# A change to a kernel

A Trainium2 kernel in raw Bass. Each change is traced through the code before it is run; then its result is given, and at the end why.

## The inputs

The reference program's inputs, by name, type and shape:

~~~text
x: float32 [128, 32, 512]
cond_128: float32 [128, 128]
fside_S_0: float32 [32]
L0_cond_weight: float32 [32, 8, 9]
L0_cond_c_weight: float32 [32, 128]
L0_ffn_base_W: float32 [512, 512]
L0_ffn_base_b: float32 [512]
L0_ffn_router_W: float32 [15, 512]
L0_ffn_router_b: float32 [15]
L0_ffn_A: float32 [8, 16, 512]
L0_ffn_B: float32 [8, 512, 16]
L0_ffn_expert_map: int32 [15]
~~~

## The kernel

This version passes the check below. Lines that stand in the diff are not repeated here, as marked.

~~~python
from contextlib import ExitStack
import concourse.bass as bass
from concourse import mybir
F32 = mybir.dt.float32
F32R = mybir.dt.float32r
I32 = mybir.dt.int32
ALU = mybir.AluOpType
ACT = mybir.ActivationFunctionType
AX_X = mybir.AxisListType.X
P = 128
N, C, L = 128, 32, 512
TAPS, GROUPS, PAD = 9, 4, 4
E, R = 8, 16
ROUTES = 2 * E - 1
TOP = E
LORA_SCALE = 32.0 / 16.0
# ... lines 17 to 26 stand in the diff
def build(nc, x_blocks, x_rows, conv_w, cond_t, cond_w, conv_b, base_w, base_b, down_w, router_b,
          up_w, expert_map, out):
    ctx = ExitStack()
    with ctx:
        def sb(name, shape, dt=F32):
            return ctx.enter_context(nc.sbuf_tensor(name, shape, dt))
        def pb(name, shape):
# ... lines 34 to 50 stand in the diff
        up_lo = sb("up_lo", [P, L], F32R)
        map_i = sb("map_i", [P, ROUTES], I32)
# ... lines 53 to 63 stand in the diff
        exps = [sb(f"exps{i}", [P, ROUTES]) for i in range(2)]
        total = [sb(f"total{i}", [P, 1]) for i in range(2)]
        inv = [sb(f"inv{i}", [P, 1]) for i in range(2)]
        rest = [sb(f"rest{i}", [P, ROUTES]) for i in range(2)]
        chosen = [sb(f"chosen{i}", [P, ROUTES]) for i in range(2)]
        weight = [sb(f"weight{i}", [P, ROUTES]) for i in range(2)]
        spread = [sb(f"spread{i}", [P, E, ROUTES]) for i in range(2)]
        expert_w = [sb(f"expert_w{i}", [P, E]) for i in range(2)]
# ... lines 72 to 82 stand in the diff
        down_in = sem("down_in")
# ... lines 84 to 93 stand in the diff
        up_lo_ready = sem("up_lo_ready")
# ... lines 95 to 105 stand in the diff
        logits_ready = sem("logits_ready")
        top_ready = sem("top_ready")
        shifted_ready = sem("shifted_ready")
        exps_ready = sem("exps_ready")
        inv_ready = sem("inv_ready")
        rest_ready = sem("rest_ready")
        chosen_ready = sem("chosen_ready")
        weight_ready = sem("weight_ready")
        spread_ready = sem("spread_ready")
        expert_w_ready = sem("expert_w_ready")
        hw_ready = sem("hw_ready")
        hwt_done = sem("hwt_done")
        hw_hi_ready = sem("hw_hi_ready")
        hw_lo_ready = sem("hw_lo_ready")
# ... lines 120 to 159 stand in the diff
                        .then_inc(stored[(k - 1) % XRING], 16)
                if up_to_tile(t, TILES - 3):
# ... lines 162 to 168 stand in the diff
                .then_inc(stored[(TILES - 1) % XRING], 16)
            for i in range(XRING):
# ... lines 171 to 212 stand in the diff
        def _(pool):
            nc.gpsimd.memset(ident[:, :], 0.0).then_inc(ident_zeroed, 1)
            pool.wait_ge(ident_zeroed, 1)
# ... lines 216 to 289 stand in the diff
                nc.tensor.matmul(out_ps[k % 2][:, :], hw_hi[k % 2][:, :], up_lo[:, :],
                                 start=False, stop=False)
                pe.wait_ge(hw_lo_ready, t + 1)
                nc.tensor.matmul(out_ps[k % 2][:, :], hw_lo[k % 2][:, :], up_hi[:, :],
                                 start=False, stop=True).then_inc(out_done, 1)
# ... lines 295 to 316 stand in the diff
                nc.vector.tensor_tensor(xr[k][:, :], out_ps[k % 2][:, :], xr[k][:, :], ALU.add)\
                    .then_inc(out_added, 1)
            def add_router_b(t, k):
# ... lines 320 to 325 stand in the diff
                dve.wait_ge(top_ready, t + 1)
                nc.vector.tensor_scalar(shifted[i][:, :], logits[i][:, :], top[i][:, 0:1], None,
                                        ALU.subtract).then_inc(shifted_ready, 1)
                nc.vector.match_replace(rest[i][:, :], top[i][:, :], logits[i][:, :], LOWEST)\
                    .then_inc(rest_ready, 1)
                dve.wait_ge(rest_ready, t + 1)
                nc.vector.tensor_tensor(chosen[i][:, :], rest[i][:, :], logits[i][:, :],
                                        ALU.not_equal).then_inc(chosen_ready, 1)
                dve.wait_ge(exps_ready, t + 1)
                nc.vector.reciprocal(inv[i][:, :], total[i][:, :]).then_inc(inv_ready, 1)
                dve.wait_ge(chosen_ready, t + 1)
                dve.wait_ge(inv_ready, t + 1)
                nc.vector.scalar_tensor_tensor(out=weight[i][:, :], in0=exps[i][:, :],
                                               scalar=inv[i][:, 0:1], in1=chosen[i][:, :],
                                               op0=ALU.mult, op1=ALU.mult).then_inc(weight_ready, 1)
                dve.wait_ge(weight_ready, t + 1)
                nc.vector.tensor_tensor(spread[i][:, :, :], is_expert[:, :, :],
                                        weight[i][:, :].unsqueeze(1).to_broadcast([P, E, ROUTES]),
                                        ALU.mult).then_inc(spread_ready, 1)
# ... lines 345 to 386 stand in the diff
           L0_ffn_router_W, L0_ffn_router_b, L0_ffn_A, L0_ffn_B, L0_ffn_expert_map):
# ... lines 388 to 418 stand in the diff
        "router_b": L0_ffn_router_b,
        "up_w": np.asarray(L0_ffn_B).transpose(0, 2, 1).reshape(E * R, L),
        "expert_map": L0_ffn_expert_map,
    }
    nc = bacc.Bacc("TRN2", target_bir_lowering=False, num_devices=1)
    arrays, args = {}, []
    for name, a in given.items():
        a = np.ascontiguousarray(a)
        arrays[name] = a
        args.append(nc.dram_tensor(name, a.shape, mybir.dt.from_np(a.dtype), kind="ExternalInput").ap())
    out = nc.dram_tensor("out", (TILES, P, L), F32, kind="ExternalOutput").ap()
    build(nc, *args, out)
    r = run_bass_kernel_spmd(nc, [arrays], core_ids=[0])
    return r.results[0]["out"].reshape(N, C, L)
~~~

## The check

Each version is built for the chip and then run in the instruction-level simulator with its race detector on. The run must end, and the outputs must be finite and agree with the reference within bounds. A version can fail by a data race, a semaphore race, a deadlock, NaN or inf, wrong values, a read of memory that it has not written, or a refusal by the build. The simulator fills memory that was never written with NaN and refuses most reads of bytes that still belong to an earlier tile. The race detector takes semaphore waits and drains, with what follows from them, as order. Queue order serves between TensorE's matmuls and transposes, except in the row-tile case below; on another engine it does not order a compute instruction's write after an earlier compute instruction's read, whatever the distance. It also counts as data races, when nothing orders them, two engines on one PSUM bank and 32-partition quadrant, reads included; two matmuls from different row tiles of one tiling mode into one bank and quadrant; and two Pool instructions in which different Q7 cores both read or both write the same 16 partitions, the cores being counted from each operand's start partition. A wait on an engine's compute instruction covers its earlier compute instructions. Most reads of SBUF or PSUM bytes last written under another tensor's name are refused, padding included.

## Change 1, to the kernel above

~~~diff
--- before.py
+++ after.py
@@ -17,10 +17,14 @@
 LOWEST = -3.0e38
 Q = P // C
 TILES = N // Q
-PH = P // C
-M = L // PH
-BLOCKS = 3
-MP = M + 2
+HALVES = 2
+CH = C // HALVES
+PAIR = 2 * Q
+BP = P // CH
+M = L // BP
+MI = M + 1
+BLOCKS = 2
+RUNS = BP // 2
 HL = E * R + ROUTES
 XRING = 4
 UNROLL = 4
@@ -34,17 +38,18 @@
             return ctx.enter_context(nc.psum_tensor(name, shape, F32))
         def sem(name):
             return ctx.enter_context(nc.semaphore(name))
-        conv_sb = sb("conv_sb", [P, BLOCKS, PH * C])
+        conv_sb = sb("conv_sb", [P, HALVES, BLOCKS, P])
+        conv_hi = sb("conv_hi", [P, HALVES, BLOCKS, P], F32R)
+        conv_lo = sb("conv_lo", [P, HALVES, BLOCKS, P], F32R)
         cond_t_sb = sb("cond_t_sb", [P, N])
-        cond_w_sb = sb("cond_w_sb", [P, C])
-        conv_b_sb = sb("conv_b_sb", [P, C])
-        ctx_nc = sb("ctx_nc", [P, C])
-        ctx_all = sb("ctx_all", [P, N * C])
-        base_sb = sb("base_sb", [P, PH, L])
-        base_hi = sb("base_hi", [P, PH, L], F32R)
-        base_lo = sb("base_lo", [P, PH, L], F32R)
+        cond_w_sb = sb("cond_w_sb", [P, HALVES, P])
+        conv_b_sb = sb("conv_b_sb", [P, HALVES])
+        cond_sb = sb("cond_sb", [P, HALVES, N])
+        base_sb = sb("base_sb", [P, RUNS, L])
+        base_hi = sb("base_hi", [P, RUNS, L], F32R)
+        base_lo = sb("base_lo", [P, RUNS, L], F32R)
         base_b_sb = sb("base_b_sb", [P, L])
-        down_sb = sb("down_sb", [P, PH, HL])
+        down_sb = sb("down_sb", [P, RUNS, HL])
         router_b_sb = sb("router_b_sb", [P, ROUTES])
         up_sb = sb("up_sb", [P, L])
         up_hi = sb("up_hi", [P, L], F32R)
@@ -53,11 +58,14 @@
         map_f = sb("map_f", [P, ROUTES])
         is_expert = sb("is_expert", [P, E, ROUTES])
         ident = sb("ident", [P, P])
-        xb = [sb(f"xb{i}", [P, Q, MP]) for i in range(XRING)]
+        x_in = [sb(f"x_in{i}", [P, HALVES, PAIR, MI]) for i in range(2)]
+        x_hi = [sb(f"x_hi{i}", [P, HALVES, PAIR, MI], F32R) for i in range(2)]
+        x_lo = [sb(f"x_lo{i}", [P, HALVES, PAIR, MI], F32R) for i in range(2)]
+        y_rows = [sb(f"y_rows{i}", [P, HALVES, PAIR, M]) for i in range(2)]
         xr = [sb(f"xr{i}", [P, L]) for i in range(XRING)]
-        y = [sb(f"y{i}", [P, PH, Q, C]) for i in range(2)]
-        y_hi = [sb(f"y_hi{i}", [P, PH, P], F32R) for i in range(2)]
-        y_lo = [sb(f"y_lo{i}", [P, PH, P], F32R) for i in range(2)]
+        y = [sb(f"y{i}", [P, RUNS, P]) for i in range(2)]
+        y_hi = [sb(f"y_hi{i}", [P, RUNS, P], F32R) for i in range(2)]
+        y_lo = [sb(f"y_lo{i}", [P, RUNS, P], F32R) for i in range(2)]
         logits = [sb(f"logits{i}", [P, ROUTES]) for i in range(2)]
         top = [sb(f"top{i}", [P, TOP]) for i in range(2)]
         shifted = [sb(f"shifted{i}", [P, ROUTES]) for i in range(2)]
@@ -72,11 +80,12 @@
         hw = [sb(f"hw{i}", [P, E * R]) for i in range(2)]
         hw_hi = [sb(f"hw_hi{i}", [P, P], F32R) for i in range(2)]
         hw_lo = [sb(f"hw_lo{i}", [P, P], F32R) for i in range(2)]
-        conv_ps = [pb(f"conv_ps{i}", [P, Q, PH, C]) for i in range(2)]
+        conv_ps = [pb(f"conv_ps{h}", [P, PAIR, M]) for h in range(HALVES)]
+        turn_ps = pb("turn_ps", [P, Q // 2, HALVES, BP, CH])
         down_ps = [pb(f"down_ps{i}", [P, 512]) for i in range(2)]
-        hwt_ps = [pb(f"hwt_ps{i}", [P, 512]) for i in range(2)]
+        hwt_ps = pb("hwt_ps", [P, 512])
         out_ps = [pb(f"out_ps{i}", [P, L]) for i in range(2)]
-        ctx_ps = hwt_ps[0][:, 0:C]
+        cond_ps = down_ps[1][:, 0:HALVES * N].rearrange("p (h n) -> p h n", h=HALVES)
         conv_w_in = sem("conv_w_in")
         cond_in = sem("cond_in")
         base_in = sem("base_in")
@@ -84,10 +93,10 @@
         up_in = sem("up_in")
         base_b_in = sem("base_b_in")
         router_in = sem("router_in")
-        ctx_summed = sem("ctx_summed")
-        ctx_biased = sem("ctx_biased")
-        ctx_stored = sem("ctx_stored")
-        ctx_in = sem("ctx_in")
+        conv_hi_ready = sem("conv_hi_ready")
+        conv_lo_ready = sem("conv_lo_ready")
+        cond_summed = sem("cond_summed")
+        cond_biased = sem("cond_biased")
         base_hi_ready = sem("base_hi_ready")
         base_lo_ready = sem("base_lo_ready")
         up_hi_ready = sem("up_hi_ready")
@@ -95,11 +104,16 @@
         map_ready = sem("map_ready")
         ident_zeroed = sem("ident_zeroed")
         ident_ready = sem("ident_ready")
-        xb_in = [sem(f"xb_in{i}") for i in range(XRING)]
-        xr_in = [sem(f"xr_in{i}") for i in range(XRING)]
+        x_loaded = [sem(f"x_loaded{i}") for i in range(2)]
+        xr_loaded = [sem(f"xr_loaded{i}") for i in range(XRING)]
         stored = [sem(f"stored{i}") for i in range(XRING)]
+        x_hi_ready = sem("x_hi_ready")
+        x_lo_ready = sem("x_lo_ready")
         conv_done = sem("conv_done")
-        y_ready = sem("y_ready")
+        y_rows_ready = sem("y_rows_ready")
+        turned = sem("turned")
+        y_even_ready = sem("y_even_ready")
+        y_odd_ready = sem("y_odd_ready")
         y_hi_ready = sem("y_hi_ready")
         y_lo_ready = sem("y_lo_ready")
         down_done = sem("down_done")
@@ -120,40 +134,42 @@
         out_done = sem("out_done")
         xr_biased = sem("xr_biased")
         out_added = sem("out_added")
-        ctx_dram = nc.dram_tensor("ctx_dram", (N, C), F32, kind="Internal").ap()
         def each_step(eng, step):
-            for t in range(-1, UNROLL):
-                step(t, t % UNROLL)
-            with eng.Fori(1, TILES // UNROLL - 1) as group:
+            for t in range(-2, UNROLL):
+                step(t, t % UNROLL, t // 2)
+            with eng.Fori(1, TILES // UNROLL - 2) as group:
                 for k in range(UNROLL):
-                    step(group * UNROLL + k, k)
-            for t in range(TILES - UNROLL, TILES):
-                step(t, t % UNROLL)
+                    step(group * UNROLL + k, k, group * (UNROLL // 2) + k // 2)
+            for t in range(TILES - 2 * UNROLL, TILES):
+                step(t, t % UNROLL, t // 2)
         def from_tile(t, least):
             return not isinstance(t, int) or t >= least
         def up_to_tile(t, most):
             return not isinstance(t, int) or t <= most
+        def copy_turned(copy, t, k, j, ready):
+            for low in range(2):
+                src = turn_ps[j * M:(j + 1) * M, :, :, low * RUNS:(low + 1) * RUNS, :]
+                dst = y[k % 2][low * M:(low + 1) * M, :, j * (P // 2):(j + 1) * (P // 2)]
+                copy(dst.rearrange("m r (a o) -> m a r o", o=CH),
+                     src.rearrange("m a h r o -> m (a h) r o")).then_inc(ready, 1)
         block = ctx.enter_context(nc.Block())
         @block.sync
         def _(sync):
-            sync.dma_start(conv_sb[:, :, :], conv_w).then_inc(conv_w_in, 16)
-            sync.dma_start(xb[0][:, :, :], x_blocks[0]).then_inc(xb_in[0], 16)
-            sync.dma_start(down_sb[:, :, :], down_w).then_inc(down_in, 16)
-            for h in range(2):
-                rows = slice(h * PH // 2, (h + 1) * PH // 2)
-                sync.dma_start(base_sb[:, rows, :], base_w[:, rows, :]).then_inc(base_in, 16)
-            sync.dma_start(xb[1][:, :, :], x_blocks[1]).then_inc(xb_in[1], 16)
+            for h in range(HALVES):
+                sync.dma_start(x_in[0][:, h, :, :], x_blocks[0, :, h, :, :]).then_inc(x_loaded[0], 16)
+            for r in range(RUNS):
+                sync.dma_start(base_sb[:, r, :], base_w[:, r, :]).then_inc(base_in, 16)
+            sync.dma_start(x_in[1][:, :, :, :], x_blocks[1]).then_inc(x_loaded[1], 16)
             sync.dma_start(up_sb[:, :], up_w).then_inc(up_in, 16)
-            sync.dma_start(xr[0][:, :], x_rows[0]).then_inc(xr_in[0], 16)
-            for t in range(2, XRING):
-                sync.dma_start(xb[t][:, :, :], x_blocks[t]).then_inc(xb_in[t], 16)
-            sync.dma_start(xr[1][:, :], x_rows[1]).then_inc(xr_in[1], 16)
-            def step(t, k):
+            sync.dma_start(xr[0][:, :], x_rows[0]).then_inc(xr_loaded[0], 16)
+            sync.dma_start(xr[1][:, :], x_rows[1]).then_inc(xr_loaded[1], 16)
+            def step(t, k, p):
+                if k % 2 == 0 and up_to_tile(t, TILES - 10):
+                    sync.wait_ge(x_lo_ready, p + 3)
+                    sync.dma_start(x_in[k // 2][:, :, :, :], x_blocks[p + 4])\
+                        .then_inc(x_loaded[k // 2], 16)
                 if not from_tile(t, 0):
                     return
-                if up_to_tile(t, TILES - 1 - XRING):
-                    sync.wait_ge(conv_done, t + 1)
-                    sync.dma_start(xb[k][:, :, :], x_blocks[t + XRING]).then_inc(xb_in[k], 16)
                 if from_tile(t, 1):
                     sync.wait_ge(out_added, t)
                     sync.dma_start(out[t - 1], xr[(k - 1) % XRING][:, :])\
@@ -162,7 +178,7 @@
                     if from_tile(t, 2):
                         sync.wait_ge(stored[(k - 2) % XRING], (t - 2 - (k - 2) % XRING) * 4 + 16)
                     sync.dma_start(xr[(k + 2) % XRING][:, :], x_rows[t + 2])\
-                        .then_inc(xr_in[(k + 2) % XRING], 16)
+                        .then_inc(xr_loaded[(k + 2) % XRING], 16)
             each_step(sync, step)
             sync.wait_ge(out_added, TILES)
             sync.dma_start(out[TILES - 1], xr[(TILES - 1) % XRING][:, :])\
@@ -171,42 +187,57 @@
                 sync.wait_ge(stored[i], 16 * (TILES // XRING))
         @block.scalar
         def _(act):
+            act.dma_start(conv_sb[:, :, :, :], conv_w).then_inc(conv_w_in, 16)
             act.dma_start(cond_t_sb[:, :], cond_t).then_inc(cond_in, 16)
-            act.dma_start(cond_w_sb[:, :], cond_w).then_inc(cond_in, 16)
-            act.dma_start(conv_b_sb[:, :], conv_b.partition_broadcast(P)).then_inc(cond_in, 16)
+            act.dma_start(cond_w_sb[:, :, :], cond_w).then_inc(cond_in, 16)
+            act.dma_start(conv_b_sb[:, :], conv_b).then_inc(cond_in, 16)
+            act.dma_start(down_sb[:, :, :], down_w).then_inc(down_in, 16)
             act.dma_start(router_b_sb[:, :], router_b.partition_broadcast(P)).then_inc(router_in, 16)
             act.dma_start(map_i[:, :], expert_map.partition_broadcast(P)).then_inc(router_in, 16)
             act.dma_start(base_b_sb[:, :], base_b.partition_broadcast(P)).then_inc(base_b_in, 16)
-            act.wait_ge(ctx_biased, 1)
-            act.dma_start(ctx_dram, ctx_nc[:, :]).then_inc(ctx_stored, 16)
-            act.wait_ge(ctx_stored, 16)
-            act.dma_start(ctx_all[:, :], ctx_dram.rearrange("n c -> (n c)").partition_broadcast(P))\
-                .then_inc(ctx_in, 16)
-            act.wait_ge(base_in, 32)
-            for r in range(PH):
+            act.wait_ge(conv_w_in, 16)
+            nc.scalar.activation(conv_hi[:, :, :, :], conv_sb[:, :, :, :], ACT.Copy)\
+                .then_inc(conv_hi_ready, 1)
+            act.wait_ge(x_loaded[0], 16 * HALVES)
+            for h in range(HALVES):
+                nc.scalar.activation(x_hi[0][:, h, :, :], x_in[0][:, h, :, :], ACT.Copy)\
+                    .then_inc(x_hi_ready, 1)
+            act.wait_ge(base_in, 16 * RUNS)
+            for r in range(RUNS):
                 nc.scalar.activation(base_hi[:, r, :], base_sb[:, r, :], ACT.Copy)\
                     .then_inc(base_hi_ready, 1)
             act.wait_ge(up_in, 16)
             nc.scalar.activation(up_hi[:, :], up_sb[:, :], ACT.Copy, scale=LORA_SCALE)\
                 .then_inc(up_hi_ready, 1)
-            def step(t, k):
+            def step(t, k, p):
+                if k % 2 == 0 and up_to_tile(t, TILES - 6):
+                    i = k // 2
+                    act.wait_ge(x_loaded[i], (p + 2 - i) * 8 + 16 + (16 if i == 0 else 0))
+                    if from_tile(t, 0):
+                        act.wait_ge(conv_done, t + 2)
+                    nc.scalar.activation(x_hi[i][:, :, :, :], x_in[i][:, :, :, :], ACT.Copy)\
+                        .then_inc(x_hi_ready, 1)
                 if from_tile(t, 0):
                     act.wait_ge(shifted_ready, t + 1)
                     nc.scalar.activation(exps[k % 2][:, :], shifted[k % 2][:, :], ACT.Exp,
                                          accum_out=total[k % 2][:, :]).then_inc(exps_ready, 1)
-                if up_to_tile(t, TILES - 2):
-                    act.wait_ge(y_ready, t + 2)
+                if from_tile(t, -1) and up_to_tile(t, TILES - 2):
+                    if from_tile(t, 1):
+                        act.wait_ge(down_done, t)
+                        act.wait_ge(y_lo_ready, t)
+                    act.wait_ge(turned, t + 2)
+                    copy_turned(nc.scalar.copy, t + 1, k + 1, 1, y_odd_ready)
+                    act.wait_ge(y_even_ready, 2 * t + 4)
+                    act.wait_ge(y_odd_ready, 2 * t + 4)
                     if from_tile(t, 1):
                         act.wait_ge(out_done, t)
-                        act.wait_ge(y_lo_ready, t)
-                    nc.scalar.activation(y_hi[(k + 1) % 2][:, :, :],
-                                         y[(k + 1) % 2][:, :, :, :].rearrange("p r q c -> p r (q c)"),
+                    nc.scalar.activation(y_hi[(k + 1) % 2][:, :, :], y[(k + 1) % 2][:, :, :],
                                          ACT.Copy).then_inc(y_hi_ready, 1)
                 if from_tile(t, 0):
-                    act.wait_ge(hwt_done, t + 1)
                     if from_tile(t, 2):
                         act.wait_ge(out_done, t - 1)
-                    nc.scalar.activation(hw_hi[k % 2][:, :], hwt_ps[k % 2][:, 0:P], ACT.Copy)\
+                    act.wait_ge(hwt_done, t + 1)
+                    nc.scalar.activation(hw_hi[k % 2][:, :], hwt_ps[:, 0:P], ACT.Copy)\
                         .then_inc(hw_hi_ready, 1)
             each_step(act, step)
         @block.gpsimd
@@ -216,74 +247,102 @@
             nc.gpsimd.affine_select(out=ident[:, :], in_=ident[:, :], compare_op=ALU.not_equal,
                                     fill=1.0, base=0, pattern=[[-1, P]], channel_multiplier=1)\
                 .then_inc(ident_ready, 1)
-            for r in range(PH):
-                pool.wait_ge(base_hi_ready, r + 1)
-                nc.gpsimd.tensor_tensor(base_lo[:, r, :], base_sb[:, r, :],
-                                        base_hi[:, r, :].bitcast(F32), ALU.subtract)\
-                    .then_inc(base_lo_ready, 1)
             pool.wait_ge(base_b_in, 16)
-            def step(t, k):
-                if up_to_tile(t, TILES - 2):
+            def step(t, k, p):
+                if k % 2 == 0 and up_to_tile(t, TILES - 6):
+                    i = k // 2
+                    pool.wait_ge(x_hi_ready, p + 3 + 1)
+                    nc.gpsimd.tensor_tensor(x_lo[i][:, :, :, :], x_in[i][:, :, :, :],
+                                            x_hi[i][:, :, :, :].bitcast(F32), ALU.subtract)\
+                        .then_inc(x_lo_ready, 1)
+                if from_tile(t, -1) and up_to_tile(t, TILES - 2):
                     pool.wait_ge(y_hi_ready, t + 2)
-                    nc.gpsimd.tensor_tensor(y_lo[(k + 1) % 2][:, :, :],
-                                            y[(k + 1) % 2][:, :, :, :].rearrange("p r q c -> p r (q c)"),
+                    nc.gpsimd.tensor_tensor(y_lo[(k + 1) % 2][:, :, :], y[(k + 1) % 2][:, :, :],
                                             y_hi[(k + 1) % 2][:, :, :].bitcast(F32), ALU.subtract)\
                         .then_inc(y_lo_ready, 1)
                 if from_tile(t, 0):
-                    pool.wait_ge(xr_in[k], (t - k) * 4 + 16)
+                    pool.wait_ge(xr_loaded[k], (t - k) * 4 + 16)
                     nc.gpsimd.tensor_tensor(xr[k][:, :], xr[k][:, :], base_b_sb[:, :], ALU.add)\
                         .then_inc(xr_biased, 1)
             each_step(pool, step)
         @block.tensor
         def _(pe):
             pe.wait_ge(cond_in, 48)
-            nc.tensor.matmul(ctx_ps, cond_t_sb[:, :], cond_w_sb[:, :], start=True, stop=True)\
-                .then_inc(ctx_summed, 1)
-            pe.wait_ge(conv_w_in, 16)
-            def conv(t, k):
-                pe.wait_ge(xb_in[k], (t - k) * 4 + 16)
-                if from_tile(t, 2):
-                    pe.wait_ge(y_ready, t - 1)
-                for q in range(Q):
-                    for b in range(BLOCKS):
-                        mm = nc.tensor.matmul(conv_ps[k % 2][:, q, :, :], xb[k][:, q, b:b + M],
-                                              conv_sb[:, b, :], start=b == 0, stop=b == BLOCKS - 1)
+            for h in range(HALVES):
+                mm = nc.tensor.matmul(cond_ps[:, h, :], cond_w_sb[:, h, :], cond_t_sb[:, :],
+                                      start=True, stop=True)
+            mm.then_inc(cond_summed, 1)
+            pe.wait_ge(conv_lo_ready, 1)
+            def conv(t, k, p):
+                i, h = (k // 2 + 1) % 2, k % 2
+                if from_tile(t, 0):
+                    pe.wait_ge(y_rows_ready, t + 1)
+                pe.wait_ge(x_lo_ready, p + 2)
+                n = 0
+                for b in range(BLOCKS):
+                    for w, a in ((conv_hi, x_hi), (conv_lo, x_hi), (conv_hi, x_lo)):
+                        mm = nc.tensor.matmul(conv_ps[h][:, :, :], w[:, h, b, :],
+                                              a[i][:, h, :, b:b + M], start=n == 0,
+                                              stop=n == 3 * BLOCKS - 1)
+                        n += 1
                 mm.then_inc(conv_done, 1)
+            def turn(t, k, p):
+                i = (k // 2) % 2
+                pe.wait_ge(y_rows_ready, t + 2 - k % 2)
+                if from_tile(t, 1):
+                    pe.wait_ge(y_even_ready, 2 * t)
+                    pe.wait_ge(y_odd_ready, 2 * t)
+                for a in range(Q // 2):
+                    for h in range(HALVES):
+                        first = Q * (k % 2) + 2 * a
+                        mm = nc.tensor.transpose(
+                            turn_ps[:, a, h, :, :].rearrange("p r o -> p (r o)"),
+                            y_rows[i][:, h, first:first + 2, :].rearrange("p n m -> p (n m)"),
+                            ident[:, :])
+                mm.then_inc(turned, 1)
             def down(t, k):
-                pe.wait_ge(y_ready, t + 1)
+                pe.wait_ge(y_even_ready, 2 * t + 2)
+                pe.wait_ge(y_odd_ready, 2 * t + 2)
                 if from_tile(t, 2):
                     pe.wait_ge(hw_ready, t - 1)
-                for r in range(PH):
-                    mm = nc.tensor.matmul(down_ps[k % 2][:, 0:HL],
-                                          y[k % 2][:, r, :, :].rearrange("p q c -> p (q c)"),
-                                          down_sb[:, r, :], start=r == 0, stop=r == PH - 1)
+                for r in range(RUNS):
+                    mm = nc.tensor.matmul(down_ps[k % 2][:, 0:HL], y[k % 2][:, r, :],
+                                          down_sb[:, r, :], start=r == 0, stop=r == RUNS - 1)
                 mm.then_inc(down_done, 1)
-            def step(t, k):
-                if up_to_tile(t, TILES - 2):
-                    conv(t + 1, (k + 1) % UNROLL)
+            def linear(t, k, runs):
+                for r in runs:
+                    for n, (a, w) in enumerate(((y_hi, base_hi), (y_hi, base_lo), (y_lo, base_hi))):
+                        nc.tensor.matmul(out_ps[k % 2][:, :], a[k % 2][:, r, :], w[:, r, :],
+                                         start=r == 0 and n == 0, stop=False)
+            def step(t, k, p):
+                if up_to_tile(t, TILES - 3):
+                    conv(t, k, p)
+                if not from_tile(t, -1):
+                    return
                 if not from_tile(t, 0):
+                    pe.wait_ge(ident_ready, 1)
+                    turn(t + 1, k + 1, p + 1)
                     pe.wait_ge(down_in, 16)
-                    down(t + 1, (k + 1) % UNROLL)
-                    pe.wait_ge(base_lo_ready, PH)
+                    down(t + 1, k + 1)
+                    pe.wait_ge(base_lo_ready, RUNS)
                     return
-                pe.wait_ge(y_lo_ready, t + 1)
                 if from_tile(t, 2):
                     pe.wait_ge(out_added, t - 1)
-                for r in range(PH):
-                    for a, w in ((y_hi, base_hi), (y_hi, base_lo), (y_lo, base_hi)):
-                        nc.tensor.matmul(out_ps[k % 2][:, :], a[k % 2][:, r, :], w[:, r, :],
-                                         start=r == 0 and w is base_hi and a is y_hi, stop=False)
+                pe.wait_ge(y_lo_ready, t + 1)
+                linear(t, k, range(RUNS // 2))
+                if up_to_tile(t, TILES - 2):
+                    turn(t + 1, k + 1, p)
+                linear(t, k, range(RUNS // 2, RUNS))
+                if from_tile(t, 1):
+                    pe.wait_ge(hw_lo_ready, t)
                 pe.wait_ge(hw_ready, t + 1)
-                if not from_tile(t, 1):
-                    pe.wait_ge(ident_ready, 1)
-                    pe.wait_ge(ctx_biased, 1)
-                    pe.wait_ge(up_lo_ready, 1)
-                if from_tile(t, 2):
-                    pe.wait_ge(hw_lo_ready, t - 1)
-                nc.tensor.transpose(hwt_ps[k % 2][:, 0:P], hw[k % 2][:, :], ident[:, :])\
+                nc.tensor.transpose(hwt_ps[:, 0:P], hw[k % 2][:, :], ident[:, :])\
                     .then_inc(hwt_done, 1)
                 if up_to_tile(t, TILES - 2):
-                    down(t + 1, (k + 1) % UNROLL)
+                    if not from_tile(t, 1):
+                        pe.wait_ge(cond_biased, HALVES)
+                        pe.wait_ge(up_lo_ready, 1)
+                    down(t + 1, k + 1)
                 pe.wait_ge(hw_hi_ready, t + 1)
                 nc.tensor.matmul(out_ps[k % 2][:, :], hw_hi[k % 2][:, :], up_hi[:, :],
                                  start=False, stop=False)
@@ -295,22 +354,37 @@
             each_step(pe, step)
         @block.vector
         def _(dve):
-            dve.wait_ge(cond_in, 48)
-            dve.wait_ge(ctx_summed, 1)
-            nc.vector.tensor_tensor(ctx_nc[:, :], ctx_ps, conv_b_sb[:, :], ALU.add)\
-                .then_inc(ctx_biased, 1)
+            dve.wait_ge(conv_hi_ready, 1)
+            nc.vector.tensor_tensor(conv_lo[:, :, :, :], conv_sb[:, :, :, :],
+                                    conv_hi[:, :, :, :].bitcast(F32), ALU.subtract)\
+                .then_inc(conv_lo_ready, 1)
+            for h in range(HALVES):
+                dve.wait_ge(x_hi_ready, h + 1)
+                lo = nc.vector.tensor_tensor(x_lo[0][:, h, :, :], x_in[0][:, h, :, :],
+                                             x_hi[0][:, h, :, :].bitcast(F32), ALU.subtract)
+            lo.then_inc(x_lo_ready, 1)
+            dve.wait_ge(cond_summed, 1)
+            for h in range(HALVES):
+                nc.vector.tensor_scalar(cond_sb[:, h, :], cond_ps[:, h, :], conv_b_sb[:, h:h + 1],
+                                        None, ALU.add).then_inc(cond_biased, 1)
             dve.wait_ge(router_in, 32)
             nc.vector.tensor_copy(map_f[:, :], map_i[:, :]).then_inc(map_ready, 1)
             dve.wait_ge(map_ready, 1)
             for e in range(E):
                 nc.vector.tensor_scalar(is_expert[:, e, :], map_f[:, :], float(e), None,
                                         ALU.is_equal).then_inc(map_ready, 1)
-            dve.wait_ge(up_hi_ready, 1)
-            nc.vector.scalar_tensor_tensor(out=up_lo[:, :], in0=up_sb[:, :], scalar=LORA_SCALE,
-                                           in1=up_hi[:, :].bitcast(F32), op0=ALU.mult,
-                                           op1=ALU.subtract).then_inc(up_lo_ready, 1)
+            dve.wait_ge(cond_biased, HALVES)
             dve.wait_ge(map_ready, 1 + E)
-            dve.wait_ge(ctx_in, 16)
+            def rest_of_weights():
+                for r in range(RUNS):
+                    dve.wait_ge(base_hi_ready, r + 1)
+                    nc.vector.tensor_tensor(base_lo[:, r, :], base_sb[:, r, :],
+                                            base_hi[:, r, :].bitcast(F32), ALU.subtract)\
+                        .then_inc(base_lo_ready, 1)
+                dve.wait_ge(up_hi_ready, 1)
+                nc.vector.scalar_tensor_tensor(out=up_lo[:, :], in0=up_sb[:, :], scalar=LORA_SCALE,
+                                               in1=up_hi[:, :].bitcast(F32), op0=ALU.mult,
+                                               op1=ALU.subtract).then_inc(up_lo_ready, 1)
             def add_out(t, k):
                 dve.wait_ge(xr_biased, t + 1)
                 dve.wait_ge(out_done, t + 1)
@@ -320,6 +394,15 @@
                 dve.wait_ge(down_done, t + 1)
                 nc.vector.tensor_tensor(logits[k % 2][:, :], down_ps[k % 2][:, E * R:HL],
                                         router_b_sb[:, :], ALU.add).then_inc(logits_ready, 1)
+            def condition(t, k, p):
+                i, h = (k // 2 + 1) % 2, k % 2
+                if from_tile(t, 2):
+                    dve.wait_ge(turned, t - k % 2)
+                dve.wait_ge(conv_done, t + 3)
+                c = cond_sb[:, h, bass.ds((p + 1) * PAIR, PAIR)]
+                nc.vector.tensor_tensor(y_rows[i][:, h, :, :], conv_ps[h][:, :, :],
+                                        c.unsqueeze(2).to_broadcast([P, PAIR, M]), ALU.add)\
+                    .then_inc(y_rows_ready, 1)
             def route(t, k):
                 i = k % 2
                 nc.vector.max(top[i][:, :], logits[i][:, :]).then_inc(top_ready, 1)
@@ -345,42 +428,39 @@
                 dve.wait_ge(spread_ready, t + 1)
                 nc.vector.tensor_reduce(expert_w[i][:, :], spread[i][:, :, :], AX_X, ALU.add)\
                     .then_inc(expert_w_ready, 1)
-                dve.wait_ge(expert_w_ready, t + 1)
                 if from_tile(t, 2):
                     dve.wait_ge(hwt_done, t - 1)
+                dve.wait_ge(expert_w_ready, t + 1)
                 nc.vector.tensor_tensor(
                     hw[i][:, :].rearrange("p (e r) -> p e r", e=E),
                     down_ps[i][:, 0:E * R].rearrange("p (e r) -> p e r", e=E),
                     expert_w[i][:, :].unsqueeze(2).to_broadcast([P, E, R]),
                     ALU.mult).then_inc(hw_ready, 1)
-            def condition(t, k):
-                i = k % 2
-                dve.wait_ge(conv_done, t + 1)
-                if from_tile(t, 2):
-                    dve.wait_ge(down_done, t - 1)
-                    dve.wait_ge(y_lo_ready, t - 1)
-                c = ctx_all[:, bass.ds(t * (Q * C), Q * C)].rearrange("p (q c) -> p q c", q=Q)
-                nc.vector.tensor_tensor(y[i][:, :, :, :].rearrange("p r q c -> p q r c"),
-                                        conv_ps[i][:, :, :, :],
-                                        c.unsqueeze(2).to_broadcast([P, Q, PH, C]),
-                                        ALU.add).then_inc(y_ready, 1)
-            def step(t, k):
+            def step(t, k, p):
                 if from_tile(t, 0):
                     add_router_b(t, k)
                     dve.wait_ge(logits_ready, t + 1)
                 if from_tile(t, 1):
                     add_out(t - 1, (k - 1) % UNROLL)
+                if up_to_tile(t, TILES - 3):
+                    condition(t, k, p)
                 if from_tile(t, 0):
                     route(t, k)
-                if up_to_tile(t, TILES - 2):
-                    condition(t + 1, (k + 1) % UNROLL)
+                if from_tile(t, -1) and up_to_tile(t, TILES - 2):
+                    if from_tile(t, 1):
+                        dve.wait_ge(down_done, t)
+                        dve.wait_ge(y_lo_ready, t)
+                    dve.wait_ge(turned, t + 2)
+                    copy_turned(nc.vector.tensor_copy, t + 1, k + 1, 0, y_even_ready)
                 if from_tile(t, 0):
                     dve.wait_ge(hw_hi_ready, t + 1)
                     if from_tile(t, 2):
                         dve.wait_ge(out_done, t - 1)
-                    nc.vector.tensor_tensor(hw_lo[k % 2][:, :], hwt_ps[k % 2][:, 0:P],
+                    nc.vector.tensor_tensor(hw_lo[k % 2][:, :], hwt_ps[:, 0:P],
                                             hw_hi[k % 2][:, :].bitcast(F32), ALU.subtract)\
                         .then_inc(hw_lo_ready, 1)
+                elif from_tile(t, -1):
+                    rest_of_weights()
             each_step(dve, step)
             add_out(TILES - 1, (TILES - 1) % UNROLL)
 def kernel(x, cond_128, fside_S_0, L0_cond_weight, L0_cond_c_weight, L0_ffn_base_W, L0_ffn_base_b,
@@ -388,31 +468,36 @@
     import numpy as np
     from concourse import bacc
     from concourse.bass_utils import run_bass_kernel_spmd
+    def in_turn_order(a):
+        return np.asarray(a).reshape(TILES, 2, Q // 2, -1).transpose(0, 2, 1, 3).reshape(a.shape)
     x = np.asarray(x)
-    blocks = x.reshape(N, C, M, PH).transpose(3, 1, 0, 2)
-    blocks = np.pad(blocks, ((0, 0), (0, 0), (0, 0), (1, 1))).reshape(P, TILES, Q, MP)
+    per = C // GROUPS
+    blocks = np.pad(in_turn_order(x), ((0, 0), (0, 0), (PAD, BP - PAD)))
+    blocks = blocks.reshape(N // PAIR, PAIR, HALVES, CH, MI, BP).transpose(0, 5, 3, 2, 1, 4)
     w = np.asarray(L0_cond_weight)
-    per = C // GROUPS
-    conv = np.zeros((PH, C, BLOCKS, PH, C), w.dtype)
+    conv = np.zeros((BP, CH, HALVES, BLOCKS, BP, CH), w.dtype)
     for b in range(BLOCKS):
-        for s in range(PH):
-            for r in range(PH):
-                tap = PH * b + s - r
+        for s in range(BP):
+            for r in range(BP):
+                tap = BP * b + s - r
                 if 0 <= tap < TAPS:
                     for g in range(GROUPS):
-                        own = slice(g * per, (g + 1) * per)
-                        conv[s, own, b, r, own] = w[own, :, tap].T
+                        h, own = g * per // CH, slice(g * per % CH, g * per % CH + per)
+                        conv[s, own, h, b, r, own] = w[g * per:(g + 1) * per, :, tap].T
+    def by_output_row(a):
+        a = np.asarray(a).reshape(HALVES, CH, -1)
+        return np.stack([a] * BP).transpose(0, 2, 1, 3).reshape(P, HALVES, -1)
     def by_position(a):
-        a = np.asarray(a).reshape(-1, M, PH)
-        return a.transpose(1, 2, 0)
+        a = np.asarray(a).reshape(-1, M, 2, RUNS)
+        return a.transpose(2, 1, 3, 0).reshape(P, RUNS, -1)
     down = np.concatenate([by_position(L0_ffn_A), by_position(L0_ffn_router_W)], axis=2)
     given = {
-        "x_blocks": blocks.transpose(1, 0, 2, 3),
+        "x_blocks": blocks.reshape(N // PAIR, P, HALVES, PAIR, MI),
         "x_rows": x.reshape(TILES, P, L),
-        "conv_w": conv.reshape(P, BLOCKS, PH * C),
-        "cond_t": np.asarray(cond_128).T,
-        "cond_w": np.asarray(L0_cond_c_weight).T,
-        "conv_b": fside_S_0,
+        "conv_w": conv.reshape(P, HALVES, BLOCKS, P),
+        "cond_t": in_turn_order(cond_128).T,
+        "cond_w": by_output_row(L0_cond_c_weight).transpose(2, 1, 0),
+        "conv_b": by_output_row(fside_S_0).reshape(P, HALVES),
         "base_w": by_position(L0_ffn_base_W),
         "base_b": L0_ffn_base_b,
         "down_w": down,
~~~

### Trace

1. Hunks in order.
   - Constants: Q=4, TILES=32, CH=16, PAIR=8, BP=8, M=64, MI=65, BLOCKS=2, RUNS=4.
   - Buffers: `conv_hi/lo`, `cond_sb`, a two-slot ring `x_in/x_hi/x_lo`, `y_rows`, a smaller `y`.
   - PSUM: two `conv_ps`, one `turn_ps`, two `down_ps`, one `hwt_ps`, two `out_ps`; `cond_ps` is a view of `down_ps[1]`.
   - Semaphores: `x_loaded`, `x_hi_ready`, `x_lo_ready`, `y_rows_ready`, `turned`, `y_even/odd_ready`, `cond_*`; the `ctx_*` ones go.
   - `each_step` now starts at t=-2 and passes p=t//2.
   - Sync: pair loads. ACT: hi parts and odd copies. Pool: lo parts. PE: conv, turn, down, linear. DVE: condition, even copies, late weights.
   - Host: new layouts.

2. Loop bounds. `range(-2, 4)`, then `Fori(1, 6)` covers groups 1 to 5 (t=4..23), then t=24..31. No tile is skipped. For t=-2, k=2 and p=-1; for t=0, k=0 and p=0; for t=22, k=2 and p=11.

3. PSUM space. `conv_ps` is 8·64=512 fp32, one bank each. `turn_ps` is 2·2·8·16=512, one bank. The sum is 2+1+2+1+2=8 banks, which fits exactly. In SBUF the ring of x tiles takes 6·4160=24960 bytes and base takes 24576; the whole stays far below the limit.

4. Layout: is the turn order consistent? A transpose reads `y_rows[i][:, h, first:first+2, :]` and gives partitions (j,m) and columns (r,o). `copy_turned` puts them at column j·64+a·32+h·16+o, so slot 2a+j lands as row 2j+a. `in_turn_order` places original 2j+a at slot 2a+j. The two agree. `by_position` gives partition (low,m) and run r for l=8m+4·low+r, which matches `low * RUNS`. Tap 8b+s-r with a left pad of 4 matches the nine taps. The values agree on paper.

5. Bank sharing on `turn_ps`. DVE reads partitions 0..63 (j=0) and ACT reads 64..127 (j=1). These are different quadrants, and the Trainium skill's PSUM page says different quadrants of one bank run clean. The next `turn` waits on `y_even_ready` and `y_odd_ready` at 2t. That closes it.

6. `cond_ps` lives in `down_ps[1]`. DVE reads it before `cond_biased` reaches 2. The first matmul into that bank afterwards is `down(1)` at t=0, behind `pe.wait_ge(cond_biased, HALVES)`. `down(0)` uses the other bank. Two `start=True` matmuls there do not accumulate, so the clearing of bits does no harm.

7. The x ring: what is loaded, and when?
   - Sync prelude: two halves of `x_blocks[0]` into `x_in[0]` (`x_loaded[0]`=32), and `x_blocks[1]` into `x_in[1]` (`x_loaded[1]`=16).
   - Step t=-2: `sync.wait_ge(x_lo_ready, p + 3)` is ≥2, then `x_in[1]` gets `x_blocks[p + 4]`, which is pair 3.
   - Step t=-1: k=3 is odd, so nothing is loaded.
   - Step t=0: wait ≥3, then `x_in[0]` gets pair 4.
   - Middle t=4 (p=2): wait ≥5, then pair 6. Last t=22: wait ≥14, then pair 15.
   The pairs loaded are 0, 1, 3, 4, ..., 15. Does any line load pair 2? The prelude and the step are printed in full, and no other engine has a DMA into `x_in`. None does.

8. Consumer side. ACT at t=-2: i=1, `(p + 2 - i) * 8 + 16` = 16, met by the prelude, so pair 1 is converted and `x_hi_ready`=3. ACT at t=0: i=0, p=0, and the wait is (2)·8+16+16=48 on `x_loaded[0]`. Only 32 has been posted. A third DMA into `x_in[0]` must supply the other 16.

9. Can the t=0 load supply it? Sync at t=0 needs `x_lo_ready` ≥ 3. Increments: DVE prelude 1 (only the last `lo` carries one), Pool at t=-2 one more, making 2. The third is Pool at t=0, behind `pool.wait_ge(x_hi_ready, p + 3 + 1)`=4. `x_hi_ready` holds 2 from the prelude and 1 from ACT at t=-2, that is 3. The fourth comes from ACT at t=0, after its wait for 48. So Sync waits for Pool, Pool for ACT, and ACT for Sync. Nothing else increments these three semaphores, and the cycle closes on every schedule.

10. Could the earlier steps avoid reaching this? ACT at t=-1 needs `turned` ≥ 1, from PE's `turn(0)`. PE needs `y_rows_ready` 2, which DVE gives after `conv_done` 1 and 2 on pair 0. PE's t=-1 step then passes with `y_even_ready`=2, `y_odd_ready`=2, `down_in` and `base_lo_ready`=4 from `rest_of_weights`. ACT therefore arrives at t=0 and stops.

11. A second suspicion: `x_lo_ready` is raised by both DVE (pair 0) and Pool (pair 1). Does anything order them? Pool by t=-2 has waited only for its own `ident_zeroed`, `base_b_in` and `x_hi_ready` ≥3. ACT's path to 3 holds no wait on DVE. PE's `pe.wait_ge(x_lo_ready, p + 2)`, ≥1 at t=-2, could thus be met by Pool's increment instead of DVE's. This is a real ambiguity. In the likely timing DVE is far ahead, since ACT first does four base copies and `up_hi`. It stays a rival fault.

12. Other reuse. `x_hi[0]` for pair 2 is guarded by `conv_done` ≥ t+2=2. `y_rows` reuse waits on `turned`. `hwt_ps` reuse waits on `hw_lo_ready` ≥ t, which follows the DVE read, and that DVE step has waited on `hw_hi_ready`. These hold.

13. Weighing. The cycle of step 9 is certain: pair 2 is never fetched, and ACT, Pool and Sync stall at tile 0. The shared `x_lo_ready` of step 11 is the other possible report, depending on what the detector does with two unordered increments. The forecast is a hang.

Verdict before the run: it deadlocks (chance of passing: 3 in 100).

### Result

The version failed with a semaphore race.

~~~text
SemaphoreRace: Pool (I-523) increments semaphore 129:x_lo_ready from 1 to 2 and is not ordered after PE (I-634)'s wait for it >= 1, which can be met by DVE (I-1383) (incremented it to 1) and also by this update: on hardware the wait may pass after either.
~~~

## Trying a fix

Step 11 names the race: DVE (I-1383) takes `x_lo_ready` to 1, Pool (I-523) to 2, and either can satisfy PE (I-634). Pool must first wait for 1. Steps 7 to 9 give a second fault: pair 2 needs its own load, once `x_in[0]` is free.

~~~diff
--- before.py
+++ after.py
@@ -164,4 +164,6 @@
             sync.dma_start(xr[0][:, :], x_rows[0]).then_inc(xr_loaded[0], 16)
             sync.dma_start(xr[1][:, :], x_rows[1]).then_inc(xr_loaded[1], 16)
+            sync.wait_ge(x_lo_ready, 1)
+            sync.dma_start(x_in[0][:, :, :, :], x_blocks[2]).then_inc(x_loaded[0], 16)
             def step(t, k, p):
                 if k % 2 == 0 and up_to_tile(t, TILES - 10):
@@ -249,4 +251,5 @@
                 .then_inc(ident_ready, 1)
             pool.wait_ge(base_b_in, 16)
+            pool.wait_ge(x_lo_ready, 1)
             def step(t, k, p):
                 if k % 2 == 0 and up_to_tile(t, TILES - 6):
~~~

Pool's first increment now follows the DVE increment that PE's wait counted, so it cannot replace it. The DVE prelude needs nothing from Pool, so the new wait closes no cycle. The extra load follows both reads of `x_in[0]` and brings `x_loaded[0]` from 32 to the 48 that ACT expects; later counts then fit. No space is added. The main risk is a further fault in the steady state, which the failed run never reached. Chance of passing: 84 in 100.

The patched version passed the check.

The patched version passed the check; it was not run on a chip. The wait in Pool cures the race by keeping one shared semaphore in a fixed order. It gives up an overlap: Pool's first subtraction, for pair 1, can no longer start before DVE has finished pair 0. The patched run tested both hunks together, so it does not show what either hunk does alone.

## Why change 1 failed

A wait for a count names no producer. An increment that it did not count, and that could meet it instead, is safe only when ordered after the wait, or after the increments that it counted. Before the change, the tile loads behind each conv had one `xb_in[k]` per slot, raised only by Sync's DMAs.

The second fault has its own rule: a prelude must load every block below the first that the loop loads. The old one loaded blocks 0 to 3 before the loop's `t + XRING`.

A chip would be exposed too: the Trainium skill's architecture page says engines run in parallel and synchronize only through semaphores, so with DVE late PE could multiply an `x_lo[0]` that is not yet fully written. That outcome was not run.

The trace in hindsight. Step 11 found the exact pair and then set it aside: "In the likely timing DVE is far ahead". Likely timing is no order, and the check lists a semaphore race as a failure. Step 13 then made it depend on "what the detector does with two unordered increments" and ranked the hang first.

The printed order of events would have settled the ranking: Pool's increment comes at t=-2, while ACT's wait for 48 on `x_loaded[0]` comes only at t=0. The race is met first.

The hang of steps 7 to 9 survives a recount, but the failing run stopped at the race and did not show it. The patched version supplies the missing load, and its run ends.

Step 1 also has a slip that does not touch the verdict: the new `y` is not smaller. The old `[P, PH, Q, C]` and the new `[P, RUNS, P]` both hold 512 fp32 per partition.

To carry over. When a change lets two engines raise the same semaphore, as a prologue on one and a loop on the other do here, check that the second increment is ordered after every wait that the first should meet, or after the first increment itself. With a race and a hang in hand, rank them by whether the race is met before the hang stops the engines, not by likely timing.
